# A change to a kernel

A Trainium2 kernel in raw Bass. Each change is traced through the code before it is run; then its result is given, and at the end why.

## The inputs

From the reference program:

~~~python
kernel_name = 'mk_flamingo_gated_d2_seqx_r4_41f237'
~~~

The reference program's inputs, by name, type and shape:

~~~text
x: float32 [2, 1024, 256]
ctx_1024: float32 [2, 77, 256]
fside_BxSxS2_0: float32 [2, 1024, 77]
g_xattn: float32 [2]
g_ffn: float32 [2]
L0_xattn_w_q: float32 [256, 256]
L0_xattn_w_k: float32 [256, 256]
L0_xattn_w_v: float32 [256, 256]
L0_xattn_w_o: float32 [256, 256]
L0_ffn_w1: float32 [1024, 256]
L0_ffn_w2: float32 [256, 1024]
L1_xattn_Wq: float32 [256, 256]
L1_xattn_bq: float32 [256]
L1_xattn_Wk: float32 [256, 256]
L1_xattn_bk: float32 [256]
L1_xattn_Wv: float32 [256, 256]
L1_xattn_bv: float32 [256]
L1_xattn_Wo: float32 [256, 256]
L1_xattn_bo: float32 [256]
L1_xattn_distance_scaling: float32 []
L1_ffn_router_w: float32 [8, 256]
L1_ffn_router_b: float32 [8]
L1_ffn_w1: float32 [8, 256, 1024]
L1_ffn_b1: float32 [8, 1024]
L1_ffn_w2: float32 [8, 1024, 256]
L1_ffn_b2: float32 [8, 256]
L1_ffn_gamma: float32 [256]
L1_ffn_beta: float32 [256]
~~~

## The kernel

This version passes the check below. Parts that the changes do not touch are left out, as marked.

~~~python
import numpy as np
from contextlib import ExitStack
import concourse.bass as bass
from concourse import mybir
F32, F16 = mybir.dt.float32, mybir.dt.float16
ALU = mybir.AluOpType
ACT = mybir.ActivationFunctionType
AX = mybir.AxisListType
B, S, D, H, KEYS, HID = 2, 1024, 256, 16, 77, 1024
HD = D // H
N = B * S
NT = N // 128
UR = 256
NU = N // UR
# ... lines 15 to 48 left out
def build(nc, io):
    es = ExitStack()
    with es:
# ... lines 52 to 109 left out
        qb = sb("qb", [128, NQ, GH, DK, UR], F16)
        vo = sb("vo", [KR, B, 2, TPH, SLOTS, VW], F16)
        vlo = sb("vlo", [KR, B, 2, TPH, SLOTS, HD], F16)
        wsum = sb("wsum", [128, 2]); ws = sb("ws", [128, 2]); wrs = sb("wrs", [128, 2, 2])
        xTf = sb("xTf", [128, NU, DK, UR])
        xTs = xTf[:, :, :, :].rearrange("p u c r -> p (u c r)").bitcast(F16).rearrange(
            "p (u a c r) -> p u a c r", u=NU, a=2, c=DK)
        q = [sb(f"q_{p}", [128, 2, DK, UR], F16) for p in ("hi", "lo")]
        mx = sb("mx", [128, 2, H + 128]);
        mT = sb("mT", [H, 2, UR], F16)
        p32b = sb("p32", [128, 4 * 2 * UR])
        p32 = p32b[0:KR, :].rearrange("p (n t r) -> p n t r", n=4, t=2)
        pp = [sb(f"pp_{p}", [128, 2 * 2 * TPH * UR], F16) for p in ("hi", "lo")]
        ph, pl = [t[0:KR, :].rearrange("p (a t r) -> p a t r", a=2, t=2 * TPH) for t in pp]
        rec = sb("rec", [128, 2, H])
        o32 = sb("o32", [128, 2, 2, D])
        oTf = sb("oTf", [128, 2, DK, UR])
        oTs = oTf[:, :, :, :].rearrange("p u c r -> p (u c r)").bitcast(F16).rearrange(
            "p (u a c r) -> p u a c r", u=2, a=2, c=DK)
        xn = sb("xn", [128, 2, 2, D]); xnk = tw_raw[:, :, :].rearrange("p a (t d) -> p (a t) d", d=D)
        st = sb("st", [128, 4, 2, 6]); mv = sb("mv", [128, 4, 2, 2]); lns = sb("lns", [128, 4, 8, 2])
        am = sb("am", [128, 3, 2]); dq1 = sb("dq1", [128, NT])
        h32, hq1 = [space[:, i * 2 * HID:(i + 1) * 2 * HID].rearrange("p (j n) -> p j n", j=2) for i in (0, 1)]
        hq = [hq1, p32b[:, :].rearrange("p (j n) -> p j n", j=2)]
        ham = sb("ham", [128, 3, 2]); dq2 = sb("dq2", [128, NT])
        hqT = wspace[:, 1].rearrange("p a b c -> p (a b c)").bitcast(F16).rearrange("p (a j c r) -> p a j c r", a=2, j=2, c=FK)
        eh32 = h32[:, :, :].rearrange("p a (b c r) -> p (a b) c r", b=2, c=2)
        ehT = [t[:, 0:2 * FK * UR].rearrange("p (a c r) -> p a c r", a=2, c=FK) for t in pp]
        y32, xgb = [hq1[:, i, :].rearrange("p (a j d) -> p a j d", a=2, j=2) for i in (0, 1)]
        def psum(name, banks):
            return es.enter_context(nc.psum_tensor(name, [128, banks, 512], F32))
        psD2, psBE, psA = psum("psD", 2), psum("psBE", 2), psum("psA", 4)
        psD = [psD2[:, i, :] for i in range(2)]
        psQ, psV, psX = psA[:, 0, :], psA[:, 1:3, :], psA[:, 3, :]
        psG = psA[:, 2, :]
        def spread(w):
            return w[:, :, :].rearrange("p k (c g r) -> p (k c) r g", c=DK, g=GH)
        def spreaded(w):
            return w[:, :, :].rearrange("p k (c r g) -> p (k c) r g", c=DK, g=GH)
# ... lines 149 to 155 stand in the diff
            return {1: psG, 3: psA[:, 1, :], 5: psA[:, 1, :]}.get(u, psX)
        def itb(l, u):
            return psX if l == 0 and u >= NU - 4 else psQ
        def acc_(u):
            return psA[:, 2 - u % 2, :]
        def eps_(n):
            return (psD2[:, 0, :], psD2[:, 1, :], psBE[:, 0, :], psBE[:, 1, :])[n % 4]
        d_x = [sem(f"d_x{u}") for u in range(NU)]
        d_ctx = sem("d_ctx"); d_row = sem("d_row"); d_col = sem("d_col")
        d_w = {k: sem(f"d_w{k[1]}{k[0]}") for k in wraw}
        d_tw1 = sem("d_tw1"); d_tw2 = sem("d_tw2"); d_ew1 = sem("d_ew1"); d_ew2 = sem("d_ew2")
        d_dist = sem("d_dist")
        d_out = [sem(f"d_out{i}") for i in (0, 1)]
        s_const = sem("s_const")
        s_gate = sem("s_gate"); s_gsc = sem("s_gsc")
        s_abs = sem("s_abs"); s_wsp = sem("s_wsp"); s_ws = sem("s_ws"); s_tw = sem("s_tw");
        s_spl = sem("s_spl"); s_wkp = sem("s_wkp"); s_wqp = sem("s_wqp")
        s_sph = sem("s_sph")
        s_kp = sem("s_kp"); s_km = sem("s_km"); s_k32 = sem("s_k32"); s_v32 = sem("s_v32"); s_vp = sem("s_vp"); s_v = sem("s_v")
        s_vop = sem("s_vop"); s_vo = sem("s_vo"); s_kt = sem("s_kt")
        d_ktb = sem("d_ktb"); d_bb = sem("d_bb"); d_q = [sem(f"d_q{i}") for i in range(NQ)]
        s_ln = sem("s_ln"); s_bt = sem("s_bt"); s_bm = sem("s_bm"); s_bias = sem("s_bias")
        c_dve = sem("c_dve"); c_pool = sem("c_pool")
        n_dve, n_pool = [0], [0]
        s_var = sem("s_var"); s_rs = sem("s_rs")
        class Stage:
            def __init__(self, tag, names):
                self.s = {n: sem(f"{n}_{tag}") for n in names.split()}
            def __getitem__(self, n):
                return self.s[n]
        A = [Stage(f"a{l}", "pq pm pmT psc ppv poT pwo pxT qhi qlo mx mTc exp phi plo norm oTh oTl res fac app xn dq q1 xTh xTl")
             for l in (0, 1)]
        F = Stage("f0", "pm1 phT pm2 pxT gelu amax q1 hTc res xn xb xTh")
        E = Stage("f1", "half pm1 pm2 relu hlo y fac xgb xb out")
        L0 = Stage("l0", "fac xn pxT xT")
        C_ONES, C_ID, C_KTB, C_SEL, C_VM, C_ID16, C_IDM = range(1, 8)
        def ge(eng, s, n):
            if n > 0:
                eng.wait_ge(s, n)
# ... lines 195 to 432 left out
        def _(act):
# ... lines 434 to 444 left out
            def tables_v(l):
                act.wait_ge(s_vp, l + 1)
                ge(act, s_v, l)
                a_(v32[:, :, :], psA[0:KEYS, 1 - l, :].rearrange("p (b d) -> p b d", b=B), ACT.Copy,
                   scale=SV).then_inc(s_v32, 1)
            def xT_hi(stage, u, bank=psX):
                act.wait_ge(stage["pxT"], u + 1)
                a_(xTs[:, u, 0, :, :], bank[:, :].rearrange("p (c r) -> p c r", c=DK), ACT.Copy).then_inc(stage["xTh"], 1)
# ... lines 453 to 554 left out
                    i = a_(xn[:, u % 2, j, :], xn[:, u % 2, j, :], ACT.Identity, scale=am[:, 2, j:j + 1],
                           bias=epsc[:, 4:5])
                i.then_inc(a["q1"], 1)
            def shifts(l, u):
                a = A[l]
                act.wait_ge(a["pmT"], u + 1)
                ge(act, a["psc"], 5 * (u - 1))
                a_(mT[:, u % 2, :], psBE[0:H, 0, 0:UR], ACT.Identity, scale=1.0 / SM,
                   bias=epsc[0:H, 6:7]).then_inc(a["mTc"], 1)
            def exponent(l, u, r):
                a, n = A[l], 5 * u + r
                if 0 <= u < NU:
                    act.wait_ge(a["psc"], n + 1)
                    ge(act, a["plo"], n - 3)
                    a_(p32[:, n % 4, :, :], psD[n % 2][0:KR, :].rearrange("p (t r) -> p t r", t=2),
                       ACT.Exp, scale=1.0 / SSC).then_inc(a["exp"], 1)
            def high(l, u, r):
                a, n = A[l], 5 * u + r
                if 0 <= u < NU:
                    act.wait_ge(a["exp"], n + 1)
                    ge(act, a["ppv"], 2 * (u - 1))
                    a_(ph[:, u % 2, 2 * r:2 * r + 2, :], p32[:, n % 4, :, :], ACT.Copy).then_inc(a["phi"], 1)
            def attn_slot(l, s):
                a = A[l]
                for r in range(6):
                    if l == 0:
                        setup(s, r)
                    if l == 1 and s in (3, 4) and r in (1, 4):
                        expert_weights(s, r)
                    u, k = (s - 2, r + 3) if r < 2 else (s - 1, r - 2)
                    if r < 5:
                        exponent(l, u, k)
                        high(l, *((u, k - 1) if k > 0 else (u - 1, 4)))
                    if r == 1 and 0 <= s - 5 < NU:
                        if l == 0:
                            u = s - 5
                            act.wait_ge(a["pxT"], u + 1)
                            a_(xTs[:, u, 0, :, :],
                               itb(l, u)[:, 0:256].bitcast(F16).rearrange("p (c r) -> p c r", c=DK),
# ... lines 594 to 605 stand in the diff
                        queries_hi(l, s + 1)
                    if l == 0 and r == 4 and s == NU - 1:
# ... lines 608 to 616 stand in the diff
                if l == 0 and 0 <= s - 4 < NU:
                    rounded(s - 4)
                if l == 0 and s == NU + 1:
                    ternary_transposed(0, (0,))
                if l == 0 and s > NU + 1:
                    ternary_transposed(s - NU - 1)
                if s < NU:
                    shifts(l, s)
            def ternary_hidden(u, halves=(0, 1)):
                f = F
                if u < NU:
                    for j in halves:
                        n = 2 * u + j
                        act.wait_ge(f["pm1"], n + 1)
                        act.wait_ge(A[0]["dq"], u + 1)
                        if n == 0:
                            act.wait_ge(s_bias, 2)
                        if u > 0:
                            act.wait_ge(f["amax"], u)
                            act.wait_ge(f["q1"], 2 * u)
                        a_(h32[:, j, :], hps(n), ACT.Gelu, scale=dq1[:, n:n + 1]).then_inc(f["gelu"], 1)
            def ternary_rounded(u):
                f = F
                for j in (0, 1):
                    n = 2 * u + j
                    act.wait_ge(f["amax"], u + 1)
                    ge(act, f["phT"], n - 3)
                    a_(hq[u % 2][:, j, :], h32[:, j, :], ACT.Identity, scale=ham[:, 2, j:j + 1],
                       bias=epsc[:, 4:5]).then_inc(f["q1"], 1)
            def ternary_transposed(u, halves=(0, 1)):
                f = F
                if 0 <= u < NU:
                    for j in halves:
                        act.wait_ge(f["phT"], 2 * u + j + 1)
                        ge(act, f["pm2"], u - 1)
                        a_(hqT[:, u % 2, j, :, :], hTps(j), ACT.Identity, bias=epsc[:, 5:6]).then_inc(f["hTc"], 1)
            def ternary_first(s):
                ternary_hidden(s)
# ... lines 655 to 661 stand in the diff
                    act.wait_ge(f["pxT"], u + 1)
                    a_(xTf[:, u, :, :].rearrange("p c r -> p (c r)"), psX[:, :], ACT.Copy).then_inc(f["xTh"], 1)
            def ternary_slot(s):
                ternary_first(s)
                ternary_second(s)
            def expert_hidden(u, steps=range(4)):
                e = E
                if u == 0:
                    act.wait_ge(s_spl, 5)
                act.wait_ge(A[1]["ppv"], min(2 * (NU - 1 + u), 2 * NU))
                ge(act, e["pm2"], u - 1)
                for r in steps:
                    n = 4 * u + r
                    act.wait_ge(e["pm1"], n + 1)
                    ge(act, e["hlo"], n - 3)
                    for i2 in (0, 1):
                        c = 2 * r + i2
                        i = a_(ehT[0][:, u % 2, c, :], eps_(n)[:, i2 * UR:(i2 + 1) * UR], ACT.Relu,
                               scale=1.0 / SW, bias=b1s[:, c:c + 1])
                        i = a_(eh32[:, n % 4, i2, :], eps_(n)[:, i2 * UR:(i2 + 1) * UR], ACT.Relu,
                               scale=1.0 / SW, bias=b1s[:, c:c + 1])
                    i.then_inc(e["relu"], 1)
            queries_hi(0, 0)
            ln0_transposed(1)
            tables_v(0)
            for s in range(NU + 1):
                attn_slot(0, s)
                if s < 3:
                    ln0_transposed(2 * s + 2)
                if s == 2:
                    ln0_applied(7)
            for s in range(1, 5):
                attn_slot(0, NU + s)
                ternary_second(s)
            for s in range(5, NU + 1):
                ternary_slot(s)
            queries_hi(1, 0)
            attn_slot(1, 0)
            ternary_slot(NU + 1)
# ... lines 701 to 714 left out
        def _(dve):
# ... lines 716 to 741 left out
            def xT_lo(stage, u, bank=psX):
                dve.wait_ge(stage["xTh"], u + 1)
                v.tensor_tensor(xTs[:, u, 1, :, :], bank[:, :].rearrange("p (c r) -> p c r", c=DK),
                                xTs[:, u, 0, :, :], ALU.subtract).then_inc(stage["xTl"], 1)
            def split_keys(l):
                dve.wait_ge(s_k32, l + 1)
                link(v.tensor_copy(ksp[0][:, :, :], k32[:, :, :]))
                link(v.tensor_tensor(ksp[1][:, :, :], k32[:, :, :], ksp[0][:, :, :], ALU.subtract))
            def keys_masked(l):
                ge(dve, d_ktb, 3 * 16 * l)
                for p in (0, 1):
                    for r in (0, 1):
                        i = v.tensor_scalar(km[:, p, :, r * KEYS:(r + 1) * KEYS],
                                            ksp[p][:, :, :].rearrange("p c (b k) -> p (c b) k", b=B), pmask[:, r:r + 1],
                                            None, ALU.mult)
                i.then_inc(s_km, 1)
# ... lines 758 to 764 left out
            def tables_v(l, step):
                if step == 0:
                    dve.wait_ge(s_v32, l + 1)
                    ge(dve, s_vop, 4 * l)
                    link(v.tensor_copy(vsp[0][:, :, 0:D], v32[:, :, :]))
                    v.tensor_tensor(vsp[1][:, :, 0:D], v32[:, :, :], vsp[0][:, :, 0:D], ALU.subtract).then_inc(s_v, 1)
                    return
                b, hf = divmod(step - 1, 2)
                dve.wait_ge(s_vop, 4 * l + step)
                for p in (0, 1):
                    src = (psG, psX)[l][0:KR, p * 240:(p + 1) * 240].rearrange("p (t s d) -> p t s d", t=TPH, s=SLOTS)
                    i = v.tensor_tensor((vo, vlo)[p][:, b, hf, :, :, 0:HD], src,
                                        vm[:, :, :].unsqueeze(3).to_broadcast([KR, TPH, SLOTS, HD]), ALU.mult)
                i.then_inc(s_vo, 1 + l)
                if l == 0:
                    v.tensor_scalar(vo[:, b, hf, :, :, HD], vm[:, :, :], SM * SONE, None, ALU.mult).then_inc(s_vo, 1)
# ... lines 781 to 799 left out
            split_keys(0)
            for i in range(2):
                keys_high(0, i)
            keys_masked(0)
# ... lines 804 to 884 left out
                v.scalar_tensor_tensor(x_u, psX[:, :].rearrange("p (j d) -> p j d", j=2), gsc[:, l:l + 1], x_u,
                                       ALU.mult, ALU.add).then_inc(a["res"], 1)
            def residual_stats(l, u, ln):
                dve.wait_ge(A[l]["res"], u + 1)
                stats(ln + u, xs[:, 2 * u:2 * u + 2, :])
            def queries_lo(l, u):
                a = A[l]
                dve.wait_ge(a["qhi"], u + 1)
                if l == 0:
                    i = v.scalar_tensor_tensor(q[1][:, u % 2, :, :].rearrange("p c r -> p (c r)"), psQ[:, :], SW,
                                               q[0][:, u % 2, :, :].rearrange("p c r -> p (c r)"), ALU.mult, ALU.subtract)
                for c in range(DK):
                    if l == 1:
                        i = v.scalar_tensor_tensor(q[1][:, u % 2, c, :], psQ[:, c * UR:(c + 1) * UR], bqs[:, c:c + 1],
                                                   q[0][:, u % 2, c, :], ALU.add, ALU.subtract)
                i.then_inc(a["qlo"], 1)
            def divide(l, u):
                a = A[l]
                dve.wait_ge(a["ppv"], 2 * u + 2)
                ge(dve, a["poT"], u - 1)
                banks = psV[:, :, 0:H * VW].rearrange("p j (h c) -> p j h c", c=VW)
                link(v.reciprocal(rec[:, :, :], banks[:, :, :, HD]))
                v.tensor_tensor(o32[:, u % 2, :, :].rearrange("p j (h d) -> p j h d", h=H), banks[:, :, :, 0:HD],
                                rec[:, :, :].unsqueeze(3).to_broadcast([128, 2, H, HD]), ALU.mult).then_inc(a["norm"], 1)
            def attn_slot(l, s, ln):
                a = A[l]
                for r in range(6):
                    j, k = divmod(r, 3)
                    if s < NU:
                        n = 6 * s + r
                        hn = (6, 6, 4)[k]
                        dve.wait_ge(a["pm"], n + 1)
                        if r == 0:
                            ge(dve, a["pmT"], s - 1)
                        pairs = mx[:, s % 2, j * H:(j + 1) * H].rearrange("p (e q) -> p q e", e=2)
                        v.tensor_reduce(pairs[:, MP[k][0]:MP[k][1]:MP[k][2], :],
                                        psBE[:, n % 2, 0:hn * KEYS].rearrange("p (q e k) -> p q e k", e=2, k=KEYS),
                                        AX.X, ALU.max).then_inc(a["mx"], 1)
                    if r == 0 and 0 <= s - 3 < NU:
# ... lines 924 to 930 stand in the diff
                    if r == 5 and s + 1 < NU:
                        queries_lo(l, s + 1)
                    u = s - 3
                    if r == 3 and l == 1 and 0 <= u < NU:
                        dve.wait_ge(a["oTh"], u + 1)
                        v.tensor_tensor(oTs[:, u % 2, 1, :, :], psX[:, :].rearrange("p (c r) -> p c r", c=DK),
                                        oTs[:, u % 2, 0, :, :], ALU.subtract).then_inc(a["oTl"], 1)
                    if r == 4 and l == 0 and 0 <= s - 4 < NU:
                        quantise(l, s - 4)
                    if r in (2, 4) and l == 1 and NU < s < NU + 3:
                        expert_hidden(s - NU - 1, (r - 2, r - 1))
                    if l == 0 and s < 4:
                        ln0_steps(s, r)
                    if l == 0 and s == 3 and r in (0, 2, 5):
                        small_columns(r)
                    if l == 0 and s == 1 and 1 <= r < 5:
                        if r == 1:
                            dve.wait_ge(s_const, C_VM)
                        tables_v(l, r)
                    if l == 0 and s == 4 and r == 0:
                        ternary_scales()
                    later_stages(l, s, r)
                if 0 <= s - 3 < NU:
                    residual(l, s - 3)
                if l == 0 and s == NU + 2:
                    residual_stats(l, s - 3, ln)
                if l == 0 and s == 7:
                    bias_low(0)
            def ternary_first(s):
                f = F
                u = s
                if u < NU:
                    g = ham
                    for j in (0, 1):
                        n = 2 * u + j
                        dve.wait_ge(f["gelu"], n + 1)
                        i = v.tensor_reduce(g[:, 0, j:j + 1], h32[:, j, :], AX.X, ALU.max, apply_absolute_value=True)
                    link(i)
                    for j in (0, 1):
                        i = v.tensor_scalar(g[:, 1, j:j + 1], g[:, 0, j:j + 1], EPS, 1.0 / 127.0, ALU.max, ALU.mult)
                    link(i)
                    ge(dve, f["q1"], 2 * u)
                    v.reciprocal(g[:, 2, :], g[:, 1, :]).then_inc(f["amax"], 1)
                    for j in (0, 1):
                        n = 2 * u + j
                        v.tensor_scalar(dq2[:, n:n + 1], g[:, 1, j:j + 1], ws[:, 1:2], gate[:, 2:3], ALU.mult, ALU.mult)
                if 5 <= s < 9:
                    if s == 5:
                        dve.wait_ge(A[0]["ppv"], 2 * NU)
                    tables_v(1, s - 4)
            def ternary_second(s):
                f = F
                u = s - 2
                if 0 <= u < NU:
                    x_u = xs[:, 2 * u:2 * u + 2, :]
                    dve.wait_ge(f["pm2"], u + 1)
                    for j in (0, 1):
                        n = 2 * u + j
                        i = v.scalar_tensor_tensor(x_u[:, j, :], psG[:, j * D:(j + 1) * D], dq2[:, n:n + 1],
                                                   x_u[:, j, :], ALU.mult, ALU.add)
                    i.then_inc(f["res"], 1)
                    dve.wait_ge(f["res"], u + 1)
                    stats(2 * NU + u, x_u)
            def ternary_slot(s):
                ternary_first(s)
                ternary_second(s)
# ... lines 997 to 1018 left out
                y = y32[:, u % 2, j, :]
                if j == 0:
                    dve.wait_ge(e["half"], 1)
                    dve.wait_ge(e["xb"], u + 1)
                    dve.wait_ge(d_out[u % 2], 16 * (u // 2))
                else:
                    dve.wait_ge(e["pm2"], u + 1)
                acc = acc_(u)[:, 0:D] if j == 0 else psX[:, D:2 * D]
                link(v.scalar_tensor_tensor(y, xnk[:, 2 * u + j, :], SY / SX, acc, ALU.mult, ALU.add))
                link(v.bn_stats(st[:, n % 4, j, :], y))
                link(v.bn_aggr(mv[:, n % 4, j, :], st[:, n % 4, j, :]))
                v.tensor_scalar(lns[:, n % 4, 0, j:j + 1], mv[:, n % 4, j, 1:2], EPS * SY * SY, None,
                                ALU.add).then_inc(s_var, 1)
            def expert_norm_half(j):
                e, u = E, NU - 1
                n = 4 * NU + u
                y = y32[:, u % 2, j, :]
                dve.wait_ge(e["fac"], u + 1 + j)
                link(v.scalar_tensor_tensor(y, y, mv[:, n % 4, j, 0:1], gg[:, :], ALU.subtract, ALU.mult))
                dve.wait_ge(e["xgb"], u + 1)
                v.scalar_tensor_tensor(y, y, lns[:, n % 4, 5, j:j + 1], xgb[:, u % 2, j, :],
                                       ALU.mult, ALU.add).then_inc(e["out"], 1)
            def expert_norm(u):
                e = E
                n = 4 * NU + u
                y = y32[:, u % 2, :, :]
                dve.wait_ge(e["fac"], u + 1)
                for j in (0, 1):
                    i = v.scalar_tensor_tensor(y[:, j, :], y[:, j, :], mv[:, n % 4, j, 0:1], gg[:, :], ALU.subtract, ALU.mult)
                link(i)
                dve.wait_ge(e["xgb"], u + 1)
                for j in (0, 1):
                    i = v.scalar_tensor_tensor(y[:, j, :], y[:, j, :], lns[:, n % 4, 5, j:j + 1], xgb[:, u % 2, j, :],
                                               ALU.mult, ALU.add)
                i.then_inc(e["out"], 1)
            queries_lo(0, 0)
            for s in range(NU + 1):
                attn_slot(0, s, NU)
                if s == 0:
# ... lines 1058 to 1072 stand in the diff
            attn_slot(1, 0, 3 * NU)
            ternary_slot(NU + 1)
            keys_high(1, 2)
            attn_slot(1, 1, 3 * NU)
            ternary_slot(NU + 2)
            keys_high(1, 3)
            attn_slot(1, 2, 3 * NU)
            ternary_slot(NU + 3)
            for s in range(3, NU + 1):
                attn_slot(1, s, 3 * NU)
            attn_slot(1, NU + 1, 3 * NU)
            attn_slot(1, NU + 2, 3 * NU)
            attn_slot(1, NU + 3, 3 * NU)
            expert_sum(0)
            expert_hidden(2, (0, 1))
            expert_norm(0)
            expert_hidden(2, (2, 3))
            expert_sum(1)
            attn_slot(1, NU + 4, 3 * NU)
            for u in range(3, NU):
                if u > 3:
                    expert_sum(u - 2)
                expert_hidden(u, (0, 1))
                expert_norm(u - 2)
                expert_hidden(u, (2, 3))
            expert_sum(NU - 2)
            expert_sum_half(0)
            expert_norm(NU - 2)
            expert_sum_half(1)
            for j in (0, 1):
                expert_norm_half(j)
        @block.tensor
        def _(pe):
            mm, tr = nc.tensor.matmul, nc.tensor.transpose
            def block(g, n, t):
                return (g * DK * B + n) * KW - g * KS + (t - g) * KR
            def x_transposes(src, done, bank=psX):
                for j in (0, 1):
                    for c in range(DK):
                        i = tr(bank[:, c * UR + j * 128:c * UR + j * 128 + 128], src[:, j, c * 128:(c + 1) * 128], id32[:, :])
                i.then_inc(done, 1)
            def tables_k(l):
                pe.wait_ge(d_ctx, 16)
                pe.wait_ge(s_wkp, l + 1)
                if l == 1:
                    pe.wait_ge(A[0]["qlo"], NU)
                    pe.wait_ge(A[0]["xTh"], NU - 5)
# ... lines 1120 to 1124 left out
            def tables_v(l):
                pe.wait_ge(d_w[l, "v"], 16)
                if l == 1:
                    pe.wait_ge(d_col, 16 * 4)
                    pe.wait_ge(A[0]["xTh"], NU - 4)
                    pe.wait_ge(s_k32, 2)
                for b in range(B):
                    o = psA[0:KEYS, 1 - l, b * D:(b + 1) * D]
                    for k in range(DK):
                        i = mm(o, ctxT[:, k, b * KEYS:(b + 1) * KEYS], wraw[l, "v"][:, k, :],
                               start=(b == 0 and k == 0), stop=(b == 1 and k == DK - 1 and l == 0))
                    if l == 1:
                        i = mm(o, ones32[0:1, 0:KEYS], bv_r[:, :], start=False, stop=(b == 1))
                i.then_inc(s_vp, 1)
            def tables_vo(l, k):
# ... lines 1140 to 1144 left out
                if l == 1:
                    pe.wait_ge(A[0]["xTh"], NU)
                    pe.wait_ge(F["xTh"], k + 1)
# ... lines 1148 to 1163 left out
            def scores(l, u, r):
# ... lines 1165 to 1167 left out
                if r == 0:
                    pe.wait_ge(d_q[u % NQ], QN[l] * (u // NQ + 1) + l * QN[0] * len(range(u % NQ, NU, NQ)))
                    if u == 0:
                        if l == 1:
                            pe.wait_ge(F["gelu"], 2 * NU)
# ... lines 1173 to 1190 left out
            def maxima(l, u, r):
# ... lines 1192 to 1205 left out
                if l == 1:
                    mm(psBE[:, n % 2, 0:hn * KEYS], idm[:, :],
                       bN[:, 2 * u + j:2 * u + j + 1, :].to_broadcast([128, hn, KEYS]), start=True, stop=False)
                    first = False
                for hf, c0, c1, o0 in (((0, 0, 6, 0),), ((1, 4, 6, 0), (0, 6, 8, 2), (1, 6, 8, 4)), ((1, 0, 4, 0),))[k]:
                    i = mm(psBE[:, n % 2, o0 * KEYS:(o0 + c1 - c0) * KEYS], q[0][:, u % 2, hf, j * 128:(j + 1) * 128],
# ... lines 1212 to 1260 left out
            def queries(l, u):
# ... lines 1262 to 1264 left out
                ge(pe, a["xTh"], u - 5)
# ... lines 1266 to 1274 left out
            def input_transposed(l, u):
                a = A[l]
                if not 0 <= u < NU:
                    return
                if itb(l, u) is psX:
                    pe.wait_ge(a["res"], min(u + 2, NU))
                else:
                    pe.wait_ge(a["qhi"], min(u + 6, NU))
                    pe.wait_ge(a["qlo"], min(u + 6, NU))
                pe.wait_ge(a["q1"] if l == 0 else a["xn"], u + 1)
                if l == 0 and u == NU - 5:
                    pe.wait_ge(s_k32, 2)
                ge(pe, a["xTh"], u)
                if l == 1:
                    ge(pe, a["xTl"], u)
                if l == 0:
                    for j in (0, 1):
                        for c in range(DK):
                            i = tr(itb(l, u)[:, (c * UR + j * 128) // 2:(c * UR + j * 128) // 2 + 64].bitcast(F16),
                                   low16(xn[:, u % 2, j, c * 128:(c + 1) * 128]), id16[:, :])
                    i.then_inc(a["pxT"], 1)
                else:
                    x_transposes(xnk[:, 2 * u:2 * u + 2, :], a["pxT"], itb(l, u))
            def outputs_transposed(l, u):
                a = A[l]
                if not 0 <= u < NU:
                    return
                if u == 0:
                    pe.wait_ge((L0["xT"], F["xTh"])[l], NU)
                pe.wait_ge(a["norm"], u + 1)
                ge(pe, a["res"], u)
                if l == 0 and u >= NU - 2:
                    pe.wait_ge(a["xTh"], u - 1)
                ge(pe, a["oTh"], u)
                if l == 1:
                    ge(pe, a["oTl"], u)
                for j in (0, 1):
                    for c in range(DK):
                        i = tr(psX[:, c * UR + j * 128:c * UR + j * 128 + 128],
                               o32[:, u % 2, j, c * 128:(c + 1) * 128], id32[:, :])
                i.then_inc(a["poT"], 1)
            def shifts_transposed(l, u):
                a = A[l]
                pe.wait_ge(a["mx"], 6 * (u + 1))
                ge(pe, a["mTc"], u)
                for j in (0, 1):
                    i = tr(psBE[:, 0, j * 128:(j + 1) * 128], mx[:, u % 2, j * H:j * H + 128], id32[:, :])
                i.then_inc(a["pmT"], 1)
            def attn_slot(l, s):
                a = A[l]
                for r in range(6):
                    if s < NU:
                        maxima(l, s, r)
                    if r < 2:
# ... lines 1329 to 1335 stand in the diff
                    if r == (1 if l == 0 and s == 1 else 3) and s + 1 < NU:
                        before(l, s + 1)
                        queries(l, s + 1)
                    if l == 0 and r == 3 and s == NU - 1:
# ... lines 1340 to 1348 stand in the diff
                    if r in (2, 4) and l == 1 and NU < s < NU + 3:
                        expert_hidden(s - NU - 1, (r - 2, r - 1))
                    if l == 0 and s == 1 and 1 <= r < 5:
                        tables_vo(l, r - 1)
                    if l == 0 and (s, r) in ((1, 3), (2, 3), (3, 0)):
                        ln0_transposes(2 * s + 1)
                    if l == 0 and s == 4 and r == 0:
                        pe.wait_ge(s_abs, 2)
                        pe.wait_ge(A[0]["qhi"], 5)
                        pe.wait_ge(A[0]["qlo"], 5)
                        mm(psQ[:, 0:2], ones32[:, :], wsum[:, :], start=True, stop=True).then_inc(s_wsp, 1)
                    if r == 4 and 0 <= s - 3 < NU:
# ... lines 1361 to 1374 stand in the diff
                pe.wait_ge((L0["xT"], F["xTh"])[l], u + 1)
                if u == 0:
                    if l == 0:
                        pe.wait_ge(s_wqp, 1)
                        pe.wait_ge(s_k32, 1)
                    if l == 1:
                        pe.wait_ge(s_spl, 1)
                        pe.wait_ge(s_wqp, 2)
                    if l == 1:
                        pe.wait_ge(s_const, C_IDM)
                        pe.wait_ge(s_bias, 2)
                        pe.wait_ge(F["hTc"], 2 * NU)
                        pe.wait_ge(F["gelu"], 2 * NU)
            def ternary_hidden(u, halves=(0, 1)):
                f = F
                if u < NU:
                    for j in halves:
                        n = 2 * u + j
                        pe.wait_ge(A[0]["xTh"], u + 1)
# ... lines 1394 to 1402 stand in the diff
                                       tw1[:, k, c * 512:(c + 1) * 512], start=(k == 0), stop=(k == DK - 1))
                        i.then_inc(f["pm1"], 1)
            def ternary_transposed(u, halves=(0, 1)):
                f = F
                if 0 <= u < NU:
                    for j in halves:
                        n = 2 * u + j
                        if n == 0:
                            pe.wait_ge(s_v32, 2)
                        if n == 1:
                            pe.wait_ge(A[0]["norm"], NU)
                        pe.wait_ge(f["q1"], n + 1)
                        ge(pe, f["hTc"], 2 * u - 1 + j)
                        for c in range(FK):
                            i = tr(hTps(j)[:, c, :], low16(hq[u % 2][:, j, c * 128:(c + 1) * 128]), id16[:, :])
                        i.then_inc(f["phT"], 1)
            def ternary_first(s):
                ternary_hidden(s)
                if 5 <= s < 9:
                    tables_vo(1, s - 5)
                ternary_transposed(s - 1)
            def ternary_second(s):
                f = F
                u = s - 2
                if 0 <= u < NU:
                    if u == 0:
                        pe.wait_ge(s_tw, 8)
                    pe.wait_ge(f["hTc"], 2 * u + 2)
                    ge(pe, f["res"], u)
                    for j in (0, 1):
                        for c in range(FK):
                            i = mm(psG[:, j * D:(j + 1) * D], hqT[:, u % 2, j, c, :], tw2[:, c, :],
                                   start=(j == 0 and c == 0), stop=(j == 1 and c == FK - 1))
                    i.then_inc(f["pm2"], 1)
                u = s - 4
                if 0 <= u < NU:
                    pe.wait_ge(f["xn"], u + 1)
                    if 1 <= u < 5:
                        pe.wait_ge(s_vo, 8 + 2 * (u - 1) + 1)
                    ge(pe, f["xTh"], u)
                    x_transposes(xn[:, u % 2, :, :], f["pxT"], psX)
            def ternary_slot(s):
                ternary_first(s)
                ternary_second(s)
            def expert_hidden(u, steps=range(4)):
                e = E
                if u == 0:
                    pe.wait_ge(s_spl, 5)
                    pe.wait_ge(A[1]["mTc"], NU)
                pe.wait_ge(A[1]["xTl"], u + 1)
                xh, xl = parts(u)
                for r in steps:
                    n = 4 * u + r
                    ge(pe, e["relu"], n - 3)
                    if n < 2:
                        pe.wait_ge(A[1]["exp"], 5 * NU)
                    for i2 in (0, 1):
                        c = slice((2 * r + i2) * 128, (2 * r + i2 + 1) * 128)
                        for k in range(DK):
                            for x_, w_ in ((xh, 0), (xl, 0), (xh, 1)):
                                i = mm(eps_(n)[:, i2 * UR:(i2 + 1) * UR], ew1[w_][:, k, c], x_[:, k, :],
                                       start=(i2 == 0 and k == 0 and x_ is xh and w_ == 0),
                                       stop=(i2 == 1 and k == DK - 1 and w_ == 1))
                    i.then_inc(e["pm1"], 1)
            def expert_out(u):
                e = E
                if u == 0:
                    pe.wait_ge(A[1]["norm"], NU)
                pe.wait_ge(e["hlo"], 4 * u + 4)
                ge(pe, e["y"], u - 1)
                last = u == NU - 1
                for j in (0, 1):
                    o = (psX if last and j == 1 else acc_(u))[:, j * D:(j + 1) * D]
                    for c in range(FK):
                        for x_, w_ in ((0, 0), (0, 1), (1, 0)):
                            i = mm(o, ehT[x_][:, u % 2, c, j * 128:(j + 1) * 128], ew2[w_][:, c, :],
                                   start=((last or j == 0) and c == 0 and x_ == 0 and w_ == 0),
                                   stop=((last or j == 1) and c == FK - 1 and x_ == 1))
# ... lines 1481 to 1486 left out
            tables_v(0)
            for s in range(NU + 1):
                attn_slot(0, s)
            for s in range(1, 5):
                attn_slot(0, NU + s)
                ternary_second(s)
# ... lines 1493 to 1546 left out
~~~

## The check

Each version is built for the chip and then run in the instruction-level simulator with its race detector on. The run must end, and the outputs must be finite and agree with the reference within bounds. A version can fail by a data race, a semaphore race, a deadlock, NaN or inf, wrong values, a read of memory that it has not written, or a refusal by the build. The simulator fills memory that was never written with NaN and refuses most reads of bytes that still belong to an earlier tile.

## Change 1, to the kernel above

~~~diff
--- before.py
+++ after.py
@@ -149,7 +149,7 @@
         def low16(t):
             return t.bitcast(F16).rearrange("p (n two) -> p n two", two=2)[:, :, 0]
         def hps(n):
-            return (psD2 if n > 0 and n % 2 == 0 else psBE)[:, :, :].rearrange("p b c -> p (b c)")
+            return (psBE, psD2)[n % 2][:, :, :].rearrange("p b c -> p (b c)")
         def hTps(j):
             return psA[:, j, :][:, :].bitcast(F16)[:, 0:FK * 128].rearrange("p (c r) -> p c r", c=FK)
         def lnb(u):
@@ -594,12 +594,14 @@
                                ACT.Identity, bias=epsc[:, 5:6]).then_inc(a["xTh"], 1)
                         else:
                             xT_hi(a, s - 5, itb(l, s - 5))
-                    if l == 0 and (s, r) == (NU + 1, 1):
-                        ternary_hidden(0, (1,))
+                    if l == 0 and (s, r) == (NU + 1, 2):
+                        ternary_hidden(0, (0,))
                     if l == 0 and (s, r) == (NU + 2, 1):
                         ternary_transposed(0, (1,))
                     if r == 2 and 0 <= s - 3 < NU:
                         outputs_hi(l, s - 3)
+                    if l == 0 and (s, r) == (NU + 1, 2):
+                        ternary_hidden(0, (1,))
                     if r == 3 and 0 <= s - 4 < NU:
                         normalised(l, s - 4)
                     if r == 4 and s + 1 < NU:
@@ -608,9 +610,9 @@
                         tables_k(1)
                     if l == 0 and r == 4 and s == NU:
                         tables_v(1)
-                        ternary_hidden(0, (0,))
                     if r == 4 and l == 0 and s > NU:
-                        ternary_rounded(s - NU - 1)
+                        if s < NU + 3:
+                            ternary_rounded(s - NU - 1)
                         ternary_hidden(s - NU)
                     if r in (2, 4) and l == 1 and NU < s < NU + 3:
                         expert_hidden(s - NU - 1, (r - 2, r - 1))
@@ -655,7 +657,7 @@
                 ternary_transposed(s - 1)
             def ternary_second(s):
                 f = F
-                if 4 <= s < NU:
+                if 2 <= s < NU:
                     ternary_rounded(s)
                 u = s - 4
                 if 0 <= u < NU:
@@ -924,7 +926,7 @@
                         divide(l, s - 3)
                     if r == (1 if s < NU else 0) and 0 <= s - 4 < (NU - 1, NU)[l]:
                         residual_stats(l, s - 4, ln)
-                    if l == 0 and r == 2 and s > NU:
+                    if l == 0 and r == 2 and NU < s < NU + 3:
                         ternary_first(s - NU - 1)
                     if r == 1 and l == 1 and 0 <= s - 5 < NU:
                         xT_lo(a, s - 5, itb(l, s - 5))
@@ -1058,15 +1060,16 @@
                     tables_v(0, 0)
             for s in range(1, 5):
                 attn_slot(0, NU + s, NU)
+                if s > 1:
+                    ternary_first(s)
+                ternary_second(s)
+                if s == 3:
+                    split_keys(1)
                 if s == 4:
-                    ternary_first(4)
-                ternary_second(s)
-            split_keys(1)
-            tables_v(1, 0)
+                    keys_masked(1)
+                    tables_v(1, 0)
             for s in range(5, NU + 1):
                 ternary_slot(s)
-                if s == 5:
-                    keys_masked(1)
                 if s in (6, 7):
                     keys_high(1, s - 6)
             queries_lo(1, 0)
@@ -1329,7 +1332,7 @@
                         scores(l, s - 2, r + 3)
                     elif r < 5:
                         scores(l, s - 1, r - 2)
-                    if r == 0:
+                    if r == 0 and (l == 1 or s != NU + 1):
                         input_transposed(l, s - 5)
                     if r == 2:
                         outputs_transposed(l, s - 3)
@@ -1340,9 +1343,10 @@
                         tables_k(1)
                     if l == 0 and r == 3 and s == NU:
                         tables_v(1)
-                    if l == 0 and (s, r) in ((NU, 3), (NU + 1, 0)):
-                        ternary_hidden(0, (s - NU,))
-                    if r == 3 and l == 0 and s > NU:
+                    if l == 0 and (s, r) == (NU + 1, 1):
+                        ternary_hidden(0, (1,))
+                        input_transposed(0, s - 5)
+                    if r == 3 and l == 0 and s > NU + 1:
                         ternary_hidden(s - NU)
                     if l == 0 and (s, r) == (NU + 2, 1):
                         ternary_transposed(0, (1,))
@@ -1361,14 +1365,17 @@
                         if s == 3 and l == 0:
                             pe.wait_ge(d_w[0, "o"], 16)
                         project(l, s - 3)
-                if l == 0 and s == NU + 1:
-                    ternary_transposed(0, (0,))
                 if l == 0 and s > NU + 1:
                     ternary_transposed(s - NU - 1)
                 values(l, s - 2, 0)
                 if s < NU:
                     shifts_transposed(l, s)
                 values(l, s - 2, 1)
+                if l == 0 and s == NU:
+                    ternary_hidden(0, (0,))
+                if l == 0 and s == NU + 1:
+                    ternary_hidden(1)
+                    ternary_transposed(0, (0,))
                 if l == 0 and s < 3:
                     ln0_transposes(2 * s + 2)
             def before(l, u):
@@ -1394,9 +1401,9 @@
                         if n == 0:
                             pe.wait_ge(s_tw, 4)
                             pe.wait_ge(A[0]["mTc"], NU)
-                        if n == 2:
+                        if n == 1:
                             pe.wait_ge(A[0]["exp"], 5 * NU)
-                        ge(pe, f["gelu"], n - 1 if n > 1 else n)
+                        ge(pe, f["gelu"], n - 1)
                         for c in (0, 1):
                             for k in range(DK):
                                 i = mm(hps(n)[:, c * 512:(c + 1) * 512], xTs[:, u, 0, k, j * 128:(j + 1) * 128],
~~~

### Trace

1. Hunks in diff order.
- `hps(n)`: even n uses `psBE`, odd n uses `psD2` (old: only even n>0 used `psD2`).
- ACT slots: `ternary_hidden(0,(0,))` and `(0,(1,))` move to (NU+1, r2), around `outputs_hi`. `ternary_rounded` leaves slot NU+3 onward, and `ternary_second` rounds from s=2.
- DVE: in-slot `ternary_first` only for slots 9 and 10, then after slots 10, 11, 12. `split_keys(1)` goes after slot 11, `keys_masked(1)` and `tables_v(1,0)` after slot 12.
- PE: tile n=0 goes to the end of slot 8, n=1 to slot 9 r1 with `input_transposed(0,4)` behind it. Tiles 2 and 3, then `ternary_transposed(0,(0,))`, go to the end of slot 9.
- PE waits: `exp` 40 moves from n=2 to n=1; the gelu wait becomes n-1.

2. PSUM for n=0, `psBE`. Earlier users are maxima (read by DVE, `mx`) and `shifts_transposed` (read by ACT, `mTc`). PE passed `a["mx"], 6 * (u + 1)` = 48 in `shifts_transposed(0,7)`, and n=0 waits `mTc` 8. Both banks are free.

3. PSUM for n=1, `psD2`. Printed scores readers are ACT `exponent`. `scores(0,7,4)` is issued at slot 9 r1, above the new call, and `exp` 40 comes from ACT slot 9 r1 (u=7, k=4), with nothing before it that needs n=1. The wait closes both banks.

4. Reuse: is `gelu >= n-1` enough? n=2 waits 1 (tile 0, `psBE`); n=3 waits 2 (tile 1, `psD2`); n=7 waits 6 (tile 5); n=15 waits 14 (tile 13). Each matches the previous tile in the same pair of banks. ACT reads `hps(n)` by the same rule after `pm1 >= n+1`. Layer 1 waits `F["gelu"], 2 * NU` before its first scores and in `before`.

5. Slot 9 for a cycle.
- PE r1: scores, n=1 (exp 40), then `input_transposed(0,4)`, which waits `res` 6 (DVE end of slot 8), `q1` 5 (ACT end of slot 8) and `xTh` 4 (ACT slot 8 r1).
- ACT r1: exp 40, high, then the `xTh` copy on `pxT` 5.
- PE r2: `outputs_transposed(0,6)` needs `norm` 7 (DVE slot 9 r0), `res` 6, `xTh` 5 and `oTh` 6. All have been issued ahead.
- ACT r2: high(7,4), gelu tile 0 on `pm1` 1 (end of PE slot 8), `outputs_hi(6)` on `poT` 7, gelu tile 1 on `pm1` 2 (PE r1). It does not block.

6. Slot 9 r4: ACT now waits `pm1` 3 and 4, which PE gives only after `project(0,6)` and `values(0,7,*)`. Could values need something behind ACT r4? Its probability input `phi` 40 was issued by ACT at r2. `oTh` 7 for the projection also came at r2. DVE slot 9 r2 `ternary_first(0)` needs gelu 2 only, and r4 `quantise(0,5)` follows ACT's r3 `normalised`. The producer of `plo` and the body of `values` are left out; no printed line puts them behind ACT r4. PE then waits gelu 1 and 2, already given. ACT's `ternary_hidden(1)` waits `amax` 1 and its own `q1` 2. PE's transpose of tile 0 waits `q1` 1 and `s_v32` 2 (ACT slot 8 r4), and ACT's copy follows at slot end. No cycle on the printed lines.

7. Slot 10. PE r1 `ternary_transposed(0,(1,))` waits `norm` 8, from DVE r0 `divide(0,7)` on `ppv` 16, given by values at the end of slot 9. PE r3 hidden(2) waits gelu 3, 4. DVE r2 `ternary_first(1)` needs gelu 4. ACT r4 rounds 1 on `amax` 2, then does hidden(2) on `pm1` 5, 6. PE end: `ternary_transposed(1)` on `q1` 3, 4 and `hTc` 1, 2. Then DVE `ternary_first(2)` on gelu 6 gives `amax` 3, and ACT `ternary_second(2)` rounds 2 on `amax` 3. DVE second(2) waits `pm2` 1, which needs `hTc` 2 from ACT slot 10 r1. It runs.

8. Slots 11 and 12. ACT hidden(3) waits `q1` 6, produced by `ternary_rounded(2)` just before slot 11. PE's `ternary_transposed(2)` waits `q1` 5, 6. ACT's copy waits `pm2` 1, from PE second(2) ahead of slot 11. Slot 12 repeats with hidden(4), `q1` 8, rounded(3). Does ACT skip or repeat a tile? Rounds 0 and 1 come in slots 9 and 10, then 2 to 7 by `2 <= s < NU`: each once. DVE first: 0, 1 in slots, 2, 3, 4 after slots, then 5 to 7: each once.

9. Buffers under the earlier rounding. `hq[0][:, j]` for u=2 waits `phT` 1 and 2, the transposes of u=0, issued by slot 10 r1. `hq[1]` is `p32b`: rounded(1) depends on `amax` 2, gelu 4, `pm1` 4, which PE issues after values of u=7. The attention use of `p32b` is therefore ordered more strongly than by `phT`. `h32` is rewritten only after `amax` u and `q1` 2u. `ham[:, 2]` is rewritten by the reciprocal only after `ge(dve, f["q1"], 2 * u)`. `dq2[:, n]` is read two steps after it is written, with linked DVE operations between.

10. Fallen waits: n=1 no longer waits for gelu 1, needed only when it shared `psBE` with n=0; it is now in `psD2`. ACT keeps `s_bias` 2 before the first write of `h32`, and it runs later than before. If some bias stage used `psD2`, its lines are left out; n=1 is behind exp 40, the last exponent of the layer.

11. Key tables. `split_keys(1)` keeps `s_k32` 2, given by ACT's slot 7 `tables_k(1)`. `keys_masked(1)` keeps `d_ktb` 48, met since layer 0 scores needed that load. It follows `amax` 5, hence gelu 10 and PE past all layer 0 scores, so the later DMA cannot overtake them. `tables_v(1,0)` precedes `tables_v(1,1)` in `ternary_first(5)`, and PE's `tables_vo(1,0)` is in slot 5. The s_var order is the same: stats(15) in slot 10, then stats(16).

12. `psG` (bank 2 of `psA`) in PE second(2) overlaps `psV`; `norm` 8 was waited at tile 1. `hTps(0)` is bank 0, cleared by `s_v32` 2. `hTps(1)` is bank 1, cleared by `norm` 8. The Trainium skill's PSUM page treats two engines in one bank and quadrant as a collision; these waits cover it.

13. Weighing: the riskiest new access is tile 1 into `psD2` beside the last scores, closed by `pe.wait_ge(A[0]["exp"], 5 * NU)`. The largest remaining doubt is a hidden wait in `values` or in the Pool order against ACT's longer wait at slot 9 r4. The forecast is a pass.

Verdict before the run: it passes the check (chance of passing: 83 in 100).

### Result

The version failed with a data race.

~~~text
PsumBankConflict: PSUM bank conflict (core 0): PE WRITE(psA) and the earlier Activation READ(psA) both use PSUM bank 7, partitions 0-31, and nothing orders them: the earlier instruction is Activation instruction #207 and engine PE is only synchronized with Activation instructions through #206.
Prior Instruction I-1671 : ACT Activation wait:S[pxT_a0]>=8 out=[dt.float16@xTf_set+7168:[[8192, 128], [1, 512]]] in=[dt.float16@psA_set+3072:[[4096, 128], [1, 512]], dt.float32@epsc_set+5:[[7, 128], [1, 1]], 1, 0] func=ActivationFunctionType.Identity  update:S[xTh_a0]++1
Current Instruction I-5008 :  PE Matmult wait:S[xn_f0]>=1 out=[dt.float32@psA_set+1536:[[2048, 128], [1, 128]]] in=[dt.float32@id32_set:[[128, 128], [1, 128]], dt.float32@xn_set:[[1024, 128], [1, 128]]] start_tensor_calc=True stop_tensor_calc=True is_transpose=True tile_size=(128, 128) tile_position=(0, 0) 
~~~

## Trying a fix

PE I-5008, waiting `xn_f0` 1, is the first `x_transposes(xn[:, u % 2, :, :], f["pxT"], psX)`, in `ternary_second(4)` after slot 12. It overwrites `psX` while ACT I-1671 (#207), the layer 0 copy of u=7, may still read it; that copy waits `pxT_a0` 8 and gives `xTh_a0` 8 at ACT slot 12 r1. PE's `ge(pe, f["xTh"], u)` asks nothing at u=0. Formerly `ternary_transposed(3)` waited `q1` 7 and 8 from `ternary_rounded(3)` at ACT slot 12 r4, behind the copy. `if 2 <= s < NU:` now rounds tile pair 3 before slot 12, so that cover is gone. PE must wait for `xTh` 8 before this first write. The other printed crossings already wait: `input_transposed` for `xTh` u, the last `outputs_transposed` for u-1, `tables_vo(1, k)` for NU.

~~~diff
--- before.py
+++ after.py
@@ -1445,4 +1445,6 @@
                 if 0 <= u < NU:
                     pe.wait_ge(f["xn"], u + 1)
+                    if u == 0:
+                        pe.wait_ge(A[0]["xTh"], NU)
                     if 1 <= u < 5:
                         pe.wait_ge(s_vo, 8 + 2 * (u - 1) + 1)
~~~

The count 8 is reached exactly by the copy in the message, so PE cannot write `psX` before it ends. No cycle arises: `input_transposed(0, 7)` at PE slot 12 r0 feeds the copy, and ACT reaches r1 without anything PE issues after the new wait. A second ordering lost with the earlier rounding, likely in left-out Pool or normalisation lines around `xn`, remains the main doubt; a pass is expected. Chance of passing: 82 in 100.

The patched version passed the check.

The pass confirms that layer 0's last read of `psX` had to be ordered before the first transpose of the later stage; the patched version was not run on a chip. The patch cures the fault with the read's own increment. The change stays whole, and PE gives up only its freedom to overwrite `psX` before that copy ends. The doubt about left-out `xn` lines was a guess, and no failure came of it.

## Why change 1 failed

The rule is the one in the message: two engines may not use one PSUM bank and the same partitions unless something orders them. The Trainium skill's PSUM page likewise forbids a TensorE write beside a ScalarE read in one bank and quadrant. Before the change a semaphore wait meant for another buffer covered the read by accident. A chip would be exposed to a collision or overwritten data whenever the two met.

The trace in hindsight. Step 8 is where the question was missed, although its counts hold. It said "Slot 12 repeats with hidden(4), `q1` 8, rounded(3)" and tested only whether the waits could be met and whether each tile was rounded once. It never asked what `q1` 8 had ordered while `ternary_rounded(3)` stood in slot 12. Step 10, headed "Fallen waits", is incomplete in the same way: it names only the `gelu` wait of n=1, not the order that `q1` 8 had carried. Step 12 reviewed `psG` and both `hTps` banks, but left out the `psX` write in the same `ternary_second`. Listing PE's printed ACT waits up to that write shows the gap: `q1` 8, `gelu` 8 and `hTc` 6 all come from before slot 12, and `xTh` stops at 7.

Step 13 named `psD2` as the riskiest access, though its `exp` 40 wait was already explicit. The patched version leaves that wait as it was.

To carry over. When a producer moves earlier on its engine, list the instructions it used to follow there and check that every engine that waits on its semaphore, and later reuses a PSUM bank or a buffer that those instructions touch, is still ordered behind them. A wait that can be met is not thereby a wait that still orders the old read.
